# A change to a kernel

A Trainium2 kernel in raw Bass. Each change is traced through the code before it is run; then its result is given, and at the end why.

## The inputs

The reference program's inputs, by name, type and shape:

~~~text
x: float32 [16, 128, 1024]
ctx_4096: float32 [16, 128, 1024]
mask_SxS2_bk0: bool [128, 128]
L0_xattn_w_q: float32 [1024, 1024]
L0_xattn_w_k: float32 [256, 1024]
L0_xattn_w_v: float32 [256, 1024]
L0_xattn_w_out: float32 [1024, 1024]
L0_ffn_w12: float32 [2048, 1024]
L0_ffn_b12: float32 [2048]
L0_ffn_w3: float32 [1024, 1024]
L0_ffn_b3: float32 [1024]
~~~

## The kernel

This version passes the check below. Parts that the changes do not touch are left out, as marked.

~~~python
from contextlib import ExitStack
from itertools import accumulate
import concourse.bass as bass
from concourse import mybir
F32 = mybir.dt.float32
F16 = mybir.dt.float16
BF16 = mybir.dt.bfloat16
U32 = mybir.dt.uint32
U8 = mybir.dt.uint8
ALU = mybir.AluOpType
ACT = mybir.ActivationFunctionType
AX_X = mybir.AxisListType.X
P = 128
D = 1024
KC = D // P
SEQ = 128
HEADS, GROUPS, DH = 32, 8, 32
HPG = HEADS // GROUPS
KV = GROUPS * DH
TOK = 16 * SEQ
U = 2
AB = U * SEQ
# ... lines 23 to 28 left out
HALF = 512
EPS = 1e-5
VW = DH + 1
EXPONENT = 0x7F800000
MASKED = -(2.0 ** 100)
HUGE = 2.0 ** 126
XN_SCALE = 2.0 ** 8
W_SCALE = 2.0 ** 13
Q_FACTOR = 2.0 ** -13 * DH ** -0.5
KV_FACTOR = 2.0 ** -20
# ... lines 39 to 41 left out
C_FFN = 2.0 ** -26
STACKED = 16 * 3
NG = GROUPS * NB
# ... lines 45 to 50 stand in the diff
SECOND_Q = {0: 1, 1: 3, 2: 5, 5: 6, 6: 7}
SECOND_K = {3: 0, 4: 1}
LAST = 7
# ... lines 54 to 118 left out
def dense_order():
    n = [("x", r, h) for r in range(2) for h in range(2)]
    n += [("q", 0, m) for m in range(GROUPS)] + [("k", 0, b) for b in range(2)]
    n += [("x", r, h) for r in range(2, 4) for h in range(2)] + [("v", 0, u) for u in range(U)]
    for t in range(1, NB + 1):
        for s in range(STEPS):
            g, name, (tile, tile2) = GROUPS * (t - 1) + s, top_at(t, s), x_tiles(t, s)
            if name:
                n.append(("turn", name))
            if first_unit(t, s):
                n.append(first_unit(t, s))
            if tile is not None:
# ... lines 131 to 137 stand in the diff
            if second_unit(t, s):
                n.append(second_unit(t, s))
            if t == NB and s in H_AT:
# ... lines 141 to 143 left out
    for s in (8, 9, 10):
        n += [("h", 0, H_AT[s], 0), ("a", NG - 11 + s), ("h", 0, H_AT[s], 1)]
# ... lines 146 to 162 left out
def done(*key):
    return DENSE[key] + 1
# ... lines 165 to 195 left out
    return 2 * (f - PLAIN) + pair
def row_low_of(d):
# ... lines 198 to 203 stand in the diff
def hi_count(*key):
    return HIGHS.index(key) + 1
def xattn_ffn(nc, x, ctx_t, mask, wq_t, wk_t, wv_t, wo_t, w12_t, b12_t, w3_t, b3_row, out):
    x_rows = x.rearrange("(r p) d -> r p d", p=P)
    out_rows = out.rearrange("(r p) d -> r p d", p=P)
    x1_dram = nc.dram_tensor("x1_scratch", (TOK, D), F32, kind="Internal").ap()
    x1_rows = x1_dram.rearrange("(r p) d -> r p d", p=P)
    q_dram = nc.dram_tensor("q_scratch", (2, 2, 2, P, 4 * AB), F16, kind="Internal").ap()
    ws_dram = nc.dram_tensor("w_scratch", (SUMS, P, 2 * HALF), F16, kind="Internal").ap()
    k_dram = nc.dram_tensor("k_scratch", (2, 2, 2, P, AB), F16, kind="Internal").ap()
    with ExitStack() as stack:
        def sb(name, shape, dt):
            return stack.enter_context(nc.sbuf_tensor(name, shape, dt))
        def sem(name):
            return stack.enter_context(nc.semaphore(name))
        KB = 512
# ... lines 220 to 222 left out
        arena_attn = sb("arena_attn", [P, 67 * KB], F16)
        def part(arena, at, size, dt=F16):
            v = arena[:, at * KB:(at + size) * KB]
            return v if dt is F16 else v.bitcast(dt)
# ... lines 227 to 237 left out
        neg_max = words[:, 440:456].rearrange("p (r h) -> p r h", r=2)
# ... lines 239 to 262 left out
        prob_t = part(arena_attn, 32, 8).rearrange("p (r u s j n) -> p r u s j n", r=2, u=U, s=2, j=HPG)
# ... lines 264 to 268 left out
        attn_t = part(arena_attn, 48, RING).rearrange("p (g s n) -> p g s n", g=RING, s=2)
        y_split = part(arena_attn, 48, 8).rearrange("p (r s d) -> p r s d", r=2, s=2)
        q_split = part(arena_attn, 48, 14).rearrange("p (j s d) -> p j s d", j=NP, s=2)
        yq = [part(arena_out, 16, 16).rearrange("p (j s c n) -> p j s c n", j=4, s=2, c=4),
              part(arena_rows, 0, 12).rearrange("p (j s c n) -> p j s c n", j=3, s=2, c=4)]
        y_late = part(arena_attn, 0, 8, F32).rearrange("p (r d) -> p r d", r=2)
        y_next = part(arena_rows, 0, 8, F32).rearrange("p (r d) -> p r d", r=2)
        raw = [part(arena_rows, 8 * r, 8, F32).rearrange("p (m h n) -> p m h n", m=2, h=2) for r in range(2)]
        w_sum = [part(arena_rows, 36, 2, F32), part(arena_rows, 38, 2, F32), part(arena_attn, 65, 2, F32)]
        y_sum = [part(arena_rows, 36, 2, F32), part(arena_rows, 38, 2, F32), part(arena_rows, 12, 2, F32)]
# ... lines 279 to 284 stand in the diff
        v_low = sb("v_low", [P, 2, U, GROUPS, DH], F16)
        stage = [part(arena_attn, at, 2).rearrange("p (s n) -> p s n", s=2) for at in (56, 58, 60)]
        stage.append(v_low.rearrange("p r u g w -> p (r u g w)").rearrange("p (s n) -> p s n", s=2))
        stage.append(v_high.rearrange("p r u g w -> p (r u g w)")[:, 0:2 * HALF].rearrange("p (s n) -> p s n", s=2))
        q_in = [part(arena_attn, at, 8, F32) for at in (8, 16, 24, 32)]
        k_in, v_in = part(arena_attn, 40, 8, F32), part(arena_attn, 48, 8, F32)
        wo_late = [look, part(arena_rows, 32, 8, F32)]
        mask_u8 = arena_attn[:, 57 * KB:57 * KB + SEQ // 2].bitcast(U8)
# ... lines 293 to 308 left out
        B_SCORE, B_SPARE = (stack.enter_context(nc.psum_tensor(name, [P, U * HALF], F32))
                            for name in ("bank_score", "bank_spare"))
        B_AV = stack.enter_context(nc.psum_tensor("bank_av", [P, HALF], F32))
        B_DENSE = [stack.enter_context(nc.psum_tensor(f"bank_dense{r}", [P, HALF], F32)) for r in range(3)]
        B_ROTATE = [*(b[:, :] for b in B_DENSE), B_SPARE[:, 0:HALF], B_SPARE[:, HALF:]]
        def bank(*key):
# ... lines 315 to 320 stand in the diff
        def normalised(r):
            if r in SHIFTED:
                return s_scaled, SHIFTED.index(r) + 1
            return s_norm, r + 1 - (len(SHIFTED) if r >= SHIFTED.stop else 0)
        def taken(name):
            if name in FIRST_TOPS:
                return s_taken, FIRST_TOPS.index(name) + 1
            return s_dread, done("spread", name)
        def scale(name, of=0):
# ... lines 330 to 389 left out
        s_dense, s_dhi, s_dread = sem("dense_done"), sem("dense_hi_done"), sem("dense_read")
# ... lines 391 to 394 left out
        s_score, s_neg, s_exp = sem("score_done"), sem("neg_max_done"), sem("exp_done")
        s_phi, s_plo = sem("prob_hi_done"), sem("first_prob_split_done")
# ... lines 397 to 402 stand in the diff
        s_chain = sem("vector_chain")
        s_const, s_const3 = sem("ffn_consts_done"), sem("ffn_out_consts_done")
# ... lines 405 to 409 left out
        def _(sp):
            def load_tile(r):
# ... lines 412 to 416 left out
                if late_tile(r) and f < PLAIN:
                    sp.wait_ge(s_dense, done("h", f - 1, MC - 1, 1))
# ... lines 419 to 426 left out
                elif r >= 2:
                    sp.wait_ge(s_dense, done("x", r - 2, 1))
                sp.dma_start(row_tile(r), x_rows[r] if n < 0 else x1_rows[n]).then_inc(loaded(r)[0], 16)
            def turn_tile(r):
                n = r - 2 * NB - FT
                sp.wait_ge(s_rsplit, n + 1)
                sp.wait_ge(s_dense, done("o", NB - 1, 3))
                sp.dma_start_transpose(turned_tile(r).rearrange("p s c n -> p (s c) n"),
                                       y_split[:, r % 2].rearrange("p s d -> p (s d)")).then_inc(s_turn[r % 2], 16)
            def turn_part(f, pair, part):
# ... lines 437 to 440 left out
                elif j0 < 4:
                    sp.wait_ge(s_dense, done("h", PLAIN - 1, MC - 1, 1))
                else:
                    sp.wait_ge(s_wsum, SUMS)
                dst = yq[j0 // 4][:, j0 % 4:(j1 - 1) % 4 + 1, :, :, P * pair:P * pair + P]
# ... lines 446 to 473 left out
            def store_out(f):
                for u in range(FT):
                    sp.wait_ge(s_dread, done("y", f, FT + u))
                    sp.dma_start(out_rows[FT * f + u], y_res[:, u]).then_inc(s_out[u], 16)
            def load_y_res(f):
                for u in range(FT):
                    if f:
                        sp.wait_ge(s_out[u], 16 * f)
                    else:
                        sp.wait_ge(s_dense, done("o", NB - 1, 3))
# ... lines 484 to 488 left out
            def spill_q(t, half):
                if t >= 2:
                    sp.wait_ge(s_qst[half], STACKED * (t - 1))
                sp.wait_ge(s_dread, done("q", t, 4 * half + 3))
# ... lines 493 to 502 left out
            def spill_k(t, b):
                if t >= 2:
                    sp.wait_ge(s_kst[b], STACKED * (t - 1))
                sp.wait_ge(s_dread, done("k", t, b))
                sp.dma_start(k_dram[t % 2, b].rearrange("s p n -> p s n"), k_part[:, :, b]).then_inc(s_kw[b], 16)
            def stack_k(t, b):
# ... lines 509 to 511 left out
                for r, piece in ((0, 0), (1, 0), (2, 1)):
                    sp.dma_start(k_stack[DH * r:DH * r + DH, b],
                                 k_dram[t % 2, b, piece].rearrange("(g d) n -> d g n", g=4)).then_inc(s_kst[b], 16)
            def turn_prob(g):
                sp.wait_ge(s_plo, plo_count(g))
                if g >= PLO_ALONE:
                    sp.wait_ge(s_plo2, g + 1 - PLO_ALONE)
                if g >= 2:
                    sp.wait_ge(s_av, g - 1)
                sp.dma_start_transpose(prob_t[:, g % 2].rearrange("p u s j n -> p (u s j) n"),
                                       p_split[:, g % 2].rearrange("p u s n -> p (u s n)"))\
                    .then_inc(s_pturn[g % 2], 16)
            def load_x_res(b, u):
                if b:
                    sp.wait_ge(s_x1[u], 16 * b)
# ... lines 527 to 529 left out
            def store_x1(b, u):
                sp.wait_ge(s_dread, done("o", b, 2 * u + 1))
                sp.dma_start(x1_rows[2 * b + u], x_res[:, u]).then_inc(s_x1[u], 16)
            def load_w12(m, *key):
                sp.wait_ge(s_dense, done(*key))
# ... lines 535 to 616 left out
            turn_prob(NG - 1)
            load_x_res(NB - 1, 1)
            for k in range(2):
                sp.wait_ge(s_score, NG)
                sp.dma_start(w3_in[k], w3_t[k]).then_inc(s_w3load[k], 16)
            sp.wait_ge(s_plo, plo_count(NG - 1))
            sp.wait_ge(s_plo2, NG - PLO_ALONE)
            sp.dma_start(late, w12_t[7]).then_inc(s_late, 16)
            for k in range(2, 4):
                sp.wait_ge(s_av, NG)
                sp.dma_start(w3_in[k], w3_t[k]).then_inc(s_w3load[k], 16)
            store_x1(NB - 1, 0)
            sp.wait_ge(s_x1[0], 16 * NB)
            sp.dma_start(b3_all, b3_row.broadcast_to([P, D])).then_inc(s_b3, 16)
            store_x1(NB - 1, 1)
            load_y_res(0)
# ... lines 633 to 645 left out
            for f in range(PLAIN - 1, NF):
# ... lines 647 to 661 left out
                else:
                    for q in range(8):
                        h, u = q // FT, q % FT
                        sp.wait_ge(s_dread, done("y", f, q))
# ... lines 666 to 673 left out
        def _(pool):
            chain, free = [0], {}
            def split(src, hi, lo, by, buf, ready, n):
# ... lines 677 to 681 left out
                pool.tensor_tensor(buf, src, spread, ALU.mult).then_inc(s_pool, 1)
# ... lines 683 to 685 left out
                pool.tensor_tensor(lo, buf, hi, ALU.subtract).then_inc(ready, 1)
# ... lines 687 to 691 left out
            def root(r):
                pool.wait_ge(s_var, r + 1)
                ins = pool.tensor_tensor(rstd[:, r % 2:r % 2 + 1], var_scaled[:, r % 2:r % 2 + 1], minus_half[:, :], ALU.pow)
                if r not in SHIFTED:
                    ins.then_inc(s_rstd, 1)
                    return
                n = SHIFTED.index(r) + 1
                ins.then_inc(s_root, 1)
                pool.wait_ge(s_root, n)
                pool.tensor_tensor(shift[:, r % 2:r % 2 + 1], neg_mean[:, r % 2:r % 2 + 1], rstd[:, r % 2:r % 2 + 1],
                                   ALU.mult).then_inc(s_shift, 1)
            def split_ctx(t, pieces=range(4)):
                pool.wait_ge(*taken(f"ctx{t}" if t else "q45_ctx0"))
                if t:
                    pool.wait_ge(s_dense, done("v", t - 1, 1))
                split_in_place(ctx_next, ctx, scale(f"ctx{t}"), "temp", s_ctx, 4 * t, pieces)
            def split_wo(n, k, pieces=range(4)):
                pool.wait_ge(s_dread, done("spread", "o"))
                split_in_place(wo_in[k] if k < 2 else wo_late[k - 2], wo[:, k], scale("o", k), "temp", s_wo, 4 * n, pieces)
            def split_w12(n, m, pieces=range(4)):
                pool.wait_ge(s_dread, done("spread", "w_in"))
                pool.wait_ge(s_w12load[m], 16)
                split_in_place(w12_in[m], w12[:, m], scale("w_in", m), "temp", s_w12, 4 * n, pieces)
            def split_w3(k):
                pool.wait_ge(s_dread, done("spread", "w_out"))
                pool.wait_ge(s_w3load[k], 16)
                split_in_place(w3_in[k], w3[:, k], scale("w_out", k), "late", s_w3, 4 * k)
            pool.memset(ident[:, :], 0.0).then_inc(s_ident, 1)
            pool.wait_ge(s_ident, 1)
# ... lines 721 to 726 stand in the diff
                root(r)
            pool.memset(v_high[:, :, :, :, DH:DH + 1], 1.0).then_inc(s_vinit, 1)
            pool.wait_ge(*taken("q23"))
            for i in range(2):
                at = slice(HALF * i, HALF * i + HALF)
                split(q_in[1][:, D + HALF * i:D + HALF * i + HALF], wq[:, 3, 0].rearrange("p c o -> p (c o)")[:, at],
                      wq[:, 3, 1].rearrange("p c o -> p (c o)")[:, at], scale("q23", 1), "temp", s_q3, i + 1)
# ... lines 734 to 736 left out
            def prob_lo(g):
                pool.wait_ge(s_phi, g + 1)
# ... lines 739 to 749 stand in the diff
                        split_wo(s // 2 - 1, WO_ORDER[s // 2 - 1], halves[s % 2])
                    if t < NB - 1 and s in (2, 3):
# ... lines 752 to 758 left out
            prob_lo(NG - 1)
            for k in range(4):
                split_w3(k)
            def add(dst, first, second, sign, ready):
                pool.tensor_tensor(dst, first, second, ALU.add if sign > 0 else ALU.subtract).then_inc(ready, 1)
            def weight_sums(c0, c1):
                for c in range(c0, c1):
# ... lines 766 to 778 left out
                    else:
                        pool.wait_ge(s_score, NG)
# ... lines 781 to 797 left out
            def with_b3(f):
                pool.wait_ge(s_yres, 64 * (f + 1))
                for u in range(FT):
                    ins = pool.tensor_tensor(y_res[:, u], y_res[:, u], b3_all, ALU.add)
# ... lines 802 to 822 left out
        def _(act):
# ... lines 824 to 854 left out
            def part_hi(f, pair):
                n = row_pair(f, pair)
                act.wait_ge(*normalised(2 * NB + FT * f + 2 * pair + 1))
                for j in range(NP):
# ... lines 859 to 872 left out
                    act.activation(q_split[:, j, 0], src, ACT.Copy).then_inc(s_qhi, 1)
            def sums_hi(c0, c1):
                for c in range(c0, c1):
                    if c == 0:
                        act.wait_ge(s_dense, done("o", NB - 1, 3))
# ... lines 878 to 880 left out
                    act.activation(stage[c % STAGES][:, 0], w_sum[c % 3], ACT.Copy, scale=sum_scale(c)).then_inc(s_uhi, 1)
            def keep(v):
# ... lines 883 to 887 left out
                act.activation(kept[v % 2], seven(v, 0), ACT.Copy).then_inc(s_kept, 1)
            def unit_silu(f, p, n):
                m = p + 4 * n
                act.wait_ge(s_mixed, NP * later_unit(f, 2 * p) + 6 + n)
                act.activation(both[:, 0, n], both[:, 0, n], ACT.Silu, bias=b12[:, m:m + 1], scale=c_hid[:, m:m + 1])\
                   .then_inc(s_silu, 1)
            def unit_hid_hi(f, p, n):
                m = p + 4 * n
                act.wait_ge(s_gated, MC * f + 2 * p + n + 1)
                if p == 0 and n == 0:
                    act.wait_ge(s_dense, done("y", f - 1, 7))
                act.activation(hid[:, 0, m], both[:, 1, n], ACT.Copy, scale=hid_scale[:, m:m + 1]).then_inc(s_hhi, 1)
            def x_hi(r, h):
                act.wait_ge(s_dense, done("x", r, h))
# ... lines 902 to 907 stand in the diff
                act.activation(attn_t[:, g % RING, 0], bank("a", g)[:, 0:AB], ACT.Copy).then_inc(s_dhi, 1)
            def q_hi(t, m):
                if m % 4 == 0 and t:
                    act.wait_ge(s_qw[m // 4], 16 * t)
                act.wait_ge(s_dense, done("q", t, m))
                act.activation(q_part[:, m // 4, 0, m % 4], bank("q", t, m)[:, 0:AB], ACT.Copy, scale=Q_FACTOR)\
                   .then_inc(s_dhi, 1)
            def k_hi(t, b):
                if t:
                    act.wait_ge(s_kw[b], 16 * t)
                act.wait_ge(s_dense, done("k", t, b))
                act.activation(k_part[:, 0, b], bank("k", t, b)[:, 0:AB], ACT.Copy, scale=KV_FACTOR).then_inc(s_dhi, 1)
            def v_hi(t, u):
                if u == 0 and t >= 2:
                    act.wait_ge(s_av, GROUPS * (t - 1))
                act.wait_ge(s_dense, done("v", t, u))
                act.activation(v_high[:, t % 2, u, :, 0:DH],
                               bank("v", t, u)[:, 0:KV].rearrange("p (g w) -> p g w", g=GROUPS), ACT.Copy,
                               scale=KV_FACTOR).then_inc(s_dhi, 1)
            def exps(g, u):
                act.wait_ge(s_neg, U * g + u + 1)
# ... lines 929 to 938 stand in the diff
            def silus(f, m):
                n = MC * f + m
                act.wait_ge(s_dense, done("h", f, m, 0))
# ... lines 942 to 947 left out
                act.activation(silu[:, m % 2], bank("h", f, m, 0)[:, :], ACT.Silu, bias=b12[:, m:m + 1],
                               scale=c_hid[:, m:m + 1]).then_inc(s_silu, 1)
            def hid_hi(f, m):
                act.wait_ge(s_gated, MC * f + m + 1)
                if f and m == 0:
                    act.wait_ge(s_dense, done("y", f - 1, 7))
                act.activation(hid[:, 0, m], gated[:, m % 2], ACT.Copy, scale=hid_scale[:, m:m + 1]).then_inc(s_hhi, 1)
            def late_hi():
                act.wait_ge(s_late, 16)
                act.wait_ge(s_w12, 28)
                act.wait_ge(s_dense, done("a", NG - 1))
# ... lines 959 to 1005 left out
            def scale_rows(r):
                act.wait_ge(s_shift, SHIFTED.index(r) + 1)
                act.activation(row_tile(r), row_tile(r), ACT.Identity, bias=shift[:, r % 2:r % 2 + 1],
                               scale=rstd[:, r % 2:r % 2 + 1]).then_inc(s_scaled, 1)
# ... lines 1010 to 1082 left out
        def _(pe):
            order = [0]
            def begin(*key):
                n, last = DENSE[key], BANKS[DENSE[key]][1]
                assert n == order[0], (key, n, order[0])
                order[0] += 1
                if last is not None:
                    pe.wait_ge(s_dread, last + 1)
                elif n in FIVE:
                    pe.wait_ge(*taken("v"))
                return bank(*key)
            def turn_top(name, *signals):
# ... lines 1095 to 1098 left out
                dst, ready = (first_top[name], s_top) if first else (begin("turn", name), s_dense)
                pe.transpose(dst[0:k, 0:P], w_max[:, at:at + k], ident[:, :]).then_inc(ready, 1)
            def spread_top(name):
# ... lines 1102 to 1104 left out
                dst, ready = (first_top[name][:, P:], s_top) if first else (begin("spread", name), s_dense)
                pe.matmul(dst[:, 0:2 * k], ones[0:k, :], diag[0:k, :, 0:k], start=True, stop=True).then_inc(ready, 1)
            def product(dst, lhs, rhs, before=None, chunks=range(KC)):
                for c in chunks:
                    if before:
                        before(c)
                    for n, (a, b) in enumerate(((0, 0), (0, 1), (1, 0))):
                        ins = pe.matmul(dst, lhs(a, c), rhs(b, c), start=(c == chunks[0] and n == 0),
                                        stop=(c == chunks[-1] and n == 2))
                ins.then_inc(s_dense, 1)
            def turn_x(r, h):
                if h == 0:
                    pe.wait_ge(*normalised(r))
                dst = begin("x", r, h)
                for c in range(4):
                    ins = pe.transpose(dst[:, P * c:P * c + P], row_tile(r)[:, P * (4 * h + c):P * (4 * h + c) + P],
# ... lines 1121 to 1127 stand in the diff
                ins.then_inc(s_dense, 1)
            def q_proj(t, m):
                if t == 0 and m == 3:
                    pe.wait_ge(s_q3, 2)
                elif t == 0:
                    pe.wait_ge(s_wlo, split_count(f"q{m}"))
                if m == 0:
                    pe.wait_ge(s_dread, done("x", 2 * t + 1, 1))
                dst = begin("q", t, m)
                product(dst[:, 0:AB], lambda s, c: wq[:, m, s, c], lambda s, c: xn[:, s, c])
            def k_proj(t, b):
# ... lines 1139 to 1143 left out
                dst = begin("k", t, b)
                product(dst[:, 0:AB], lambda s, c: wk[:, s, c, P * b:P * b + P], lambda s, c: ctx[:, c // 2, s, c % 2],
                        ctx_piece)
            def v_proj(t, u):
                if t == 0:
                    pe.wait_ge(s_wlo, split_count("v"))
                dst = begin("v", t, u)
                product(dst[:, 0:KV], lambda s, c: ctx[:, c // 2, s, c % 2, P * u:P * u + P], lambda s, c: wv[:, s, c])
            def scores(g):
# ... lines 1153 to 1158 left out
                if g >= 1:
                    pe.wait_ge(s_neg, U * g)
                for u in range(U):
                    for j in range(HPG):
                        ins = pe.matmul(B_SCORE[:, HALF * u + SEQ * j:HALF * u + SEQ * j + SEQ],
                                        q_stack[0:3 * DH, m // 4, j, m % 4, SEQ * u:SEQ * u + SEQ],
                                        k_stack[0:3 * DH, m // 4, m % 4, SEQ * u:SEQ * u + SEQ],
                                        start=True, stop=True)
                ins.then_inc(s_score, 1)
            def weigh(g):
                a, m = g // GROUPS, g % GROUPS
# ... lines 1170 to 1179 stand in the diff
                        pe.matmul(B_AV[:, at:at + VW], prob_t[:, g % 2, u, 0, j], v_high[:, a % 2, u, m],
                                  start=True, stop=False)
                        pe.matmul(B_AV[:, at:at + DH], prob_t[:, g % 2, u, 0, j], v_low[:, a % 2, u, m],
                                  start=False, stop=False)
                        ins = pe.matmul(B_AV[:, at:at + VW], prob_t[:, g % 2, u, 1, j], v_high[:, a % 2, u, m],
                                        start=False, stop=True)
                ins.then_inc(s_av, 1)
# ... lines 1187 to 1193 stand in the diff
                    pe.wait_ge(s_wlo, split_count("o"))
                dst = begin("o", b, q)
                product(dst[:, :].rearrange("p (k o) -> p k o", k=2),
                        lambda s, c: attn_t[:, (GROUPS * b + c) % RING, s, P * u:P * u + P],
                        lambda s, c: wo[:, 2 * h:2 * h + 2, c // 2, s, c % 2])
            def hidden(f, m, k):
                if f == 0 and m < 7:
                    pe.wait_ge(s_w12, 4 * W12_ORDER.index(m) + 2 * k + 2)
                elif k == 0 and f == 0:
                    pe.wait_ge(s_wlo, split_count("late"))
                if m == 0 and k == 0 and f == 0:
                    pe.wait_ge(s_dread, done("x", 2 * NB + FT - 1, 1))
# ... lines 1206 to 1208 left out
                dst = begin("h", f, m, k)
                product(dst[:, :], lambda s, c: w12[:, m, 2 * k + c // 4, s, c % 4],
                        lambda s, c: yn[f % 2][:, s, c])
            def ffn_out(f, q):
# ... lines 1213 to 1221 left out
                dst = begin("y", f, q)
                product(dst[:, :].rearrange("p (k o) -> p k o", k=2), lambda s, c: hid[:, s, c, P * u:P * u + P],
                        lambda s, c: w3[:, 2 * h:2 * h + 2, c // 2, s, c % 2], last_hidden, chunks)
            def seven_products(f, i):
                v = later_unit(f, i)
                for j in range(NP):
                    for part, (j0, _) in enumerate(PARTS):
# ... lines 1229 to 1231 left out
                        n = NSUM * v + j - 2
                        pe.wait_ge(s_slot[n % SLOTS], 16 * (n // SLOTS + 1))
# ... lines 1234 to 1240 stand in the diff
                        pe.wait_ge(s_mixed, NP * (last // NP) + FREED[last % NP])
                    weights, rows = weights_of(v, j), rows_of(j)
                    for c in range(4):
                        for n, (a, b) in enumerate(((0, 0), (0, 1), (1, 0))):
                            ins = pe.matmul(seven(v, j), weights[:, a, P * c:P * c + P], rows[:, b, c],
                                            start=(c == 0 and n == 0), stop=(c == 3 and n == 2))
                    ins.then_inc(s_seven, 1)
# ... lines 1248 to 1295 left out
            for t in range(1, NB + 1):
                for s in range(STEPS):
                    g, name, (tile, tile2) = GROUPS * (t - 1) + s, top_at(t, s), x_tiles(t, s)
# ... lines 1299 to 1301 left out
                    elif name:
                        turn_top(name, (s_max, max_count(name)))
                    unit(first_unit(t, s))
                    if tile is not None:
                        turn_x(tile, 0)
# ... lines 1307 to 1313 stand in the diff
                        turn_x(tile2, 1)
                    unit(second_unit(t, s))
                    if t == NB and s in H_AT:
# ... lines 1317 to 1323 stand in the diff
                turn_attn(NG - 11 + s)
                if s < 10:
                    weigh(NG + s - 10)
# ... lines 1327 to 1345 left out
        def _(dve):
            links = [0]
            def link(ins):
                ins.then_inc(s_chain, 1)
                links[0] += 1
                dve.wait_ge(s_chain, links[0])
            def gather_top(name):
# ... lines 1353 to 1356 left out
                else:
                    dve.wait_ge(s_dense, done("turn", name))
                    ins = dve.tensor_reduce(top[0:k, 0:1], bank("turn", name)[0:k, 0:P], AX_X, ALU.max)
                    ins.then_inc(s_dread, 1)
                    dve.wait_ge(s_dread, done("turn", name))
                if name == "b12":
                    dve.tensor_copy(diag[0:1, 0:2, 0:1], top[0:1, 0:1].rearrange("p (a b) -> p a b", a=1)
                                    .broadcast_to([1, 2, 1])).then_inc(s_diag, 1)
# ... lines 1365 to 1411 left out
            def o_low(i):
                if i == 0:
                    dve.wait_ge(s_whi, split_count("o"))
                ins = dve.scalar_tensor_tensor(out=wo[:, 2, i, 1].rearrange("p c o -> p (c o)"),
# ... lines 1416 to 1426 left out
            def row_stats(r):
                src = row_tile(r)
                dve.wait_ge(*loaded(r))
                for h in range(2):
                    ins = dve.bn_stats(stats[:, h, :], src[:, HALF * h:HALF * h + HALF])
# ... lines 1432 to 1492 left out
            def unit_gate(f, p, n):
# ... lines 1494 to 1496 left out
                dve.scalar_tensor_tensor(out=both[:, 1, n], in0=both[:, 1, n], scalar=b2_scaled[:, m:m + 1],
                                         in1=both[:, 0, n], op0=ALU.add, op1=ALU.mult).then_inc(s_gated, 1)
            def unit_hid_lo(f, p, n):
                m = p + 4 * n
                dve.wait_ge(s_hhi, MC * f + 2 * p + n + 1)
                dve.scalar_tensor_tensor(out=hid[:, 1, m], in0=both[:, 1, n], scalar=hid_scale[:, m:m + 1],
                                         in1=hid[:, 0, m], op0=ALU.mult, op1=ALU.subtract).then_inc(s_hid, 1)
            def x_lo(r, h):
                dst = turned_tile(r)
                dve.wait_ge(s_dhi, hi_count("x", r, h))
                dve.tensor_tensor(dst[:, 1, 4 * h:4 * h + 4], bank("x", r, h)[:, :].rearrange("p (c n) -> p c n", c=4),
                                  dst[:, 0, 4 * h:4 * h + 4], ALU.subtract).then_inc(s_dread, 1)
            def low(dst, src, factor, hi, key):
                dve.wait_ge(s_dhi, hi_count(*key))
                dve.scalar_tensor_tensor(out=dst, in0=src, scalar=factor, in1=hi, op0=ALU.mult, op1=ALU.subtract)\
                   .then_inc(s_dread, 1)
# ... lines 1513 to 1520 left out
            def block_scales(a):
                dve.tensor_scalar(c_neg[:, a % 2], score_base[:, :], w_es[:, 0, col(f"ctx{a}")], -1.0, ALU.mult,
                                  ALU.mult).then_inc(s_scales, 1)
                dve.wait_ge(s_scales, a + 1)
            def mask_scores(g):
# ... lines 1526 to 1533 left out
                for h in range(U * HPG):
                    ins = dve.tensor_tensor_reduce(out=e[:, g % 2, h // HPG, SEQ * (h % HPG):SEQ * (h % HPG) + SEQ],
                                                   in0=B_SCORE[:, SEQ * h:SEQ * h + SEQ], in1=mask_add[:, :],
                                                   scale=c_neg[:, a % 2, m:m + 1], scalar=HUGE, op0=ALU.add, op1=ALU.min,
                                                   accum_out=neg_max[:, g % 2, h:h + 1])
                    if h % HPG == HPG - 1:
                        ins.then_inc(s_neg, 1)
            def prob_lo(g):
                n = U if g < PLO_ALONE else 1
# ... lines 1543 to 1557 stand in the diff
            def output_scales(b):
                dve.tensor_scalar(c_out[:, :], out_base[:, :], w_es[:, 0, col(f"ctx{b}")], None, ALU.mult)\
                   .then_inc(s_cout, 1)
                dve.wait_ge(s_cout, b + 1)
            def residual(b, q):
# ... lines 1563 to 1565 left out
                dve.wait_ge(s_dense, done("o", b, q))
                for n in range(2):
                    cols = x_res[:, u, HALF * h + 256 * n:HALF * h + 256 * n + 256]
                    ins = dve.scalar_tensor_tensor(out=cols, in0=bank("o", b, q)[:, 256 * n:256 * n + 256],
                                                   scalar=c_out[:, 2 * h + n:2 * h + n + 1], in1=cols,
                                                   op0=ALU.mult, op1=ALU.add)
                ins.then_inc(s_dread, 1)
            def first_half_read(f, m):
                dve.wait_ge(s_silu, MC * f + m + 1)
                dve.wait_ge(s_dread, done("h", f, m, 0) - 1)
                dve.sem_inc(s_dread, 1)
            def gate(f, m):
                n = MC * f + m
                dve.wait_ge(s_dense, done("h", f, m, 1))
                dve.wait_ge(s_silu, n + 1)
                dve.scalar_tensor_tensor(out=gated[:, m % 2], in0=bank("h", f, m, 1)[:, :], scalar=b2_scaled[:, m:m + 1],
                                         in1=silu[:, m % 2], op0=ALU.add, op1=ALU.mult).then_inc(s_gated, 1)
                dve.wait_ge(s_gated, n + 1)
                dve.sem_inc(s_dread, 1)
            def hid_lo(f, m):
                dve.wait_ge(s_hhi, MC * f + m + 1)
                dve.scalar_tensor_tensor(out=hid[:, 1, m], in0=gated[:, m % 2], scalar=hid_scale[:, m:m + 1],
                                         in1=hid[:, 0, m], op0=ALU.mult, op1=ALU.subtract).then_inc(s_hid, 1)
# ... lines 1589 to 1604 left out
            def ffn_residual(f, q):
# ... lines 1606 to 1609 left out
                for k in range(2):
                    cols = y_res[:, u, HALF * h + 256 * k:HALF * h + 256 * k + 256]
                    ins = dve.scalar_tensor_tensor(out=cols, in0=bank("y", f, q)[:, 256 * k:256 * k + 256],
# ... lines 1613 to 1666 left out
            dve.tensor_scalar(mask_add[:, :], mask_u8[:, :], -1.0, -MASKED, ALU.add, ALU.mult).then_inc(s_mask_add, 1)
# ... lines 1668 to 1682 left out
            for t in range(1, NB + 1):
# ... lines 1684 to 1690 left out
                for s in range(STEPS):
# ... lines 1692 to 1703 left out
                        x_lo(tile, 0)
                        x_lo(tile, 1)
                    if t == NB and s in H_AT:
# ... lines 1707 to 1712 stand in the diff
                        max_of(look_at(t, s), look, s_look, look_count(look_at(t, s)))
                    if look_at(t, s) == "w7":
                        in_pairs()
# ... lines 1716 to 1759 left out
            for u in range(FT):
                ins = dve.tensor_tensor(y_res[:, u], y_res[:, u], b3_all, ALU.add)
# ... lines 1762 to 1845 left out
~~~

## The check

Each version is built for the chip and then run in the instruction-level simulator with its race detector on. The run must end, and the outputs must be finite and agree with the reference within bounds. A version can fail by a data race, a semaphore race, a deadlock, NaN or inf, wrong values, a read of memory that it has not written, or a refusal by the build. The simulator fills memory that was never written with NaN and refuses most reads of bytes that still belong to an earlier tile.

## Change 1, to the kernel above

~~~diff
--- before.py
+++ after.py
@@ -45,6 +45,8 @@
 RING = 11
 PLO_ALONE = 11
 PLO_AWAY = range(12, 48)
+NORMED = range(8, 48)
+P_SCALE = 2.0 ** 14
 STEPS = GROUPS
 FIRST_Q = {0: 0, 1: 2, 2: 4}
 FIRST_O = {3: 0, 4: 1, 5: 2, 6: 3}
@@ -131,7 +133,7 @@
                 n += [("x", tile, 0), ("x", tile, 1)]
             if t == NB and s in H_AT:
                 n.append(("h", 0, H_AT[s], 0))
-            if g >= 3:
+            if g >= 3 and g - 3 not in NORMED:
                 n.append(("a", g - 3))
             if tile2 is not None:
                 n += [("x", tile2, 0), ("x", tile2, 1)]
@@ -198,6 +200,14 @@
     return NP * (d // NSUM) + RIGHT.index(d % NSUM) + 1
 def later_unit(f, i):
     return UNITS * (f - PLAIN) + i
+def by_vector(g):
+    return g in NORMED and g % GROUPS < 2
+def by_pool(g):
+    return g in NORMED and g % GROUPS >= 2
+def normed_count(g, kind=lambda n: n in NORMED):
+    return sum(kind(n) for n in range(g + 1))
+def divided_count(g):
+    return g + 1 - normed_count(g)
 def plo_count(g):
     return sum(n not in PLO_AWAY for n in range(g + 1))
 SHIFTED = range(4, 2 * NB + FT)
@@ -279,6 +289,10 @@
         both = part(arena_attn, 0, 8, F32).rearrange("p (k m n) -> p k m n", k=2, m=2)
         terms = part(arena_attn, 62, 5, F32).rearrange("p (r n) -> p r n", r=5)
         kept, with_6, with_5, with_7 = [terms[:, 0], terms[:, 1]], terms[:, 2], terms[:, 3], terms[:, 4]
+        p_sum = part(arena_attn, 59, 1, F32)[:, 0:2 * U * HPG].rearrange("p (r u j) -> p r u j", r=2, u=U)
+        inv_pool = part(arena_attn, 60, 1, F32)[:, 0:U * HPG].rearrange("p (u j) -> p u j", u=U)
+        minus_one = part(arena_attn, 62, 1, F32)[:, 0:1]
+        inv_vector = part(arena_attn, 61, 1, F32)[:, 0:U * HPG].rearrange("p (u j) -> p u j", u=U)
         k_stack = part(arena_attn, 63, 4).rearrange("p (b g n) -> p b g n", b=2, g=4)
         temp_late = part(arena_attn, 63, 2, F32)
         v_high = sb("v_high", [P, 2, U, GROUPS, VW], F16)
@@ -315,6 +329,8 @@
             return B_ROTATE[BANKS[DENSE[key]][0]]
         first_top = {"q01": B_AV[:, :], "q23": B_SCORE[:, 0:HALF], "q45_ctx0": B_SCORE[:, HALF:],
                      "q67_k": B_SPARE[:, 0:HALF], "v": B_SPARE[:, HALF:], "ctx1": B_AV[:, :]}
+        def av_half(g):
+            return B_AV[:, AB * (g % 2):AB * (g % 2) + AB]
         def col(name, of=None):
             at, k = COL[name]
             return slice(at, at + k) if of is None else slice(at + of, at + of + 1)
@@ -397,6 +413,10 @@
         s_plo2 = sem("second_prob_split_done")
         s_pturn = [sem("even_prob_turned"), sem("odd_prob_turned")]
         s_av, s_inv, s_avread = sem("av_done"), sem("inv_sum_done"), sem("attn_ready")
+        s_minus_one = sem("minus_one_done")
+        s_pinv, s_pnorm = sem("pool_inv_sum_done"), sem("prob_normed_by_pool")
+        s_vinv, s_vnorm = sem("vector_inv_sum_done"), sem("prob_normed_by_vector")
+        s_ahi, s_alo = sem("normed_attn_hi_done"), sem("normed_attn_lo_done")
         s_scales, s_cout = sem("block_scales_done"), sem("c_out_done")
         s_xres = [sem("x_res_loaded_0"), sem("x_res_loaded_1")]
         s_x1 = [sem("x1_stored_0"), sem("x1_stored_1")]
@@ -721,6 +741,8 @@
             pool.affine_select(out=ident[:, :], in_=ident[:, :], compare_op=ALU.not_equal, fill=1.0, base=0,
                                pattern=[[-1, P]], channel_multiplier=1).then_inc(s_ident, 1)
             pool.memset(minus_half[:, :], -0.5).then_inc(s_ones, 1)
+            pool.memset(minus_one, -1.0).then_inc(s_minus_one, 1)
+            pool.wait_ge(s_minus_one, 1)
             pool.memset(ones[:, :], 1.0).then_inc(s_ones, 1)
             pool.wait_ge(s_ones, 2)
             for r in range(2):
@@ -739,11 +761,26 @@
                 for u in range(0 if g in PLO_AWAY else 1, U):
                     ins = pool.tensor_tensor(p_split[:, g % 2, u, 1], e[:, g % 2, u], p_split[:, g % 2, u, 0], ALU.subtract)
                 ins.then_inc(s_plo2, 1)
+            def norm_prob(g):
+                n = normed_count(g - 1, by_pool)
+                for u in range(U):
+                    pool.wait_ge(s_exp, 2 * g + u + 1)
+                    pool.tensor_scalar(inv_pool[:, u], p_sum[:, g % 2, u], 1 / P_SCALE, None, ALU.mult).then_inc(s_pinv, 1)
+                    pool.wait_ge(s_pinv, 2 * (U * n + u) + 1)
+                    pool.tensor_tensor(inv_pool[:, u], inv_pool[:, u], minus_one.broadcast_to([P, HPG]), ALU.pow)\
+                        .then_inc(s_pinv, 1)
+                    pool.wait_ge(s_pinv, 2 * (U * n + u) + 2)
+                    heads = e[:, g % 2, u].rearrange("p (j n) -> p j n", j=HPG)
+                    ins = pool.tensor_tensor(heads, heads, inv_pool[:, u].rearrange("p (j o) -> p j o", o=1)
+                                             .broadcast_to([P, HPG, SEQ]), ALU.mult)
+                ins.then_inc(s_pnorm, 1)
             halves = range(2), range(2, 4)
             for t in range(1, NB + 1):
                 for s in range(STEPS):
                     if GROUPS * (t - 1) + s > PLO_ALONE:
                         prob_lo(GROUPS * (t - 1) + s - 1)
+                    if by_pool(GROUPS * (t - 1) + s):
+                        norm_prob(GROUPS * (t - 1) + s)
                     if t < NB and s in (0, 1):
                         split_ctx(t, halves[s])
                     if t == 1 and s >= 2:
@@ -902,6 +939,12 @@
                 act.activation(turned_tile(r)[:, 0, 4 * h:4 * h + 4],
                                bank("x", r, h)[:, :].rearrange("p (c n) -> p c n", c=4), ACT.Copy).then_inc(s_dhi, 1)
             def attn_hi(g):
+                if g in NORMED:
+                    act.wait_ge(s_av, g + 1)
+                    if g >= RING:
+                        act.wait_ge(s_dense, done("o", (g - RING) // GROUPS, 3))
+                    act.activation(attn_t[:, g % RING, 0], av_half(g), ACT.Copy, scale=1 / P_SCALE).then_inc(s_ahi, 1)
+                    return
                 act.wait_ge(s_dense, done("a", g))
                 if g >= RING:
                     act.wait_ge(s_dense, done("o", (g - RING) // GROUPS, 3))
@@ -929,10 +972,19 @@
                 for j in range(HPG):
                     h = HPG * u + j
                     head = e[:, g % 2, u, SEQ * j:SEQ * j + SEQ]
-                    ins = act.activation(head, head, ACT.Exp, bias=neg_max[:, g % 2, h:h + 1], scale=-1.0)
+                    if g in NORMED:
+                        ins = act.activation(head, head, ACT.Exp, bias=neg_max[:, g % 2, h:h + 1], scale=-1.0,
+                                             accum_out=p_sum[:, g % 2, u, j:j + 1])
+                    else:
+                        ins = act.activation(head, head, ACT.Exp, bias=neg_max[:, g % 2, h:h + 1], scale=-1.0)
                 ins.then_inc(s_exp, 1)
             def prob_hi(g):
-                act.wait_ge(s_exp, 2 * g + 2)
+                if by_pool(g):
+                    act.wait_ge(s_pnorm, normed_count(g, by_pool))
+                elif by_vector(g):
+                    act.wait_ge(s_vnorm, normed_count(g, by_vector))
+                else:
+                    act.wait_ge(s_exp, 2 * g + 2)
                 if g >= 2:
                     act.wait_ge(s_pturn[g % 2], 16 * (g // 2))
                 act.activation(p_split[:, g % 2, :, 0], e[:, g % 2], ACT.Copy).then_inc(s_phi, 1)
@@ -1121,7 +1173,7 @@
                                        ident[:, :])
                 ins.then_inc(s_dense, 1)
             def turn_attn(g):
-                pe.wait_ge(s_avread, g + 1)
+                pe.wait_ge(s_avread, divided_count(g))
                 dst = begin("a", g)
                 for u in range(U):
                     ins = pe.transpose(dst[:, P * u:P * u + P], attn[:, P * u:P * u + P], ident[:, :])
@@ -1170,10 +1222,23 @@
                 pe.wait_ge(s_pturn[g % 2], 16 * (g // 2 + 1))
                 if m == 0:
                     pe.wait_ge(s_dread, done("v", a, 1))
-                if g:
-                    pe.wait_ge(s_avread, g)
-                else:
+                if g == 0:
                     pe.wait_ge(*taken("ctx1"))
+                if divided_count(g - 1):
+                    pe.wait_ge(s_avread, divided_count(g - 1))
+                before = normed_count(g - 2 if g in NORMED else g - 1)
+                if before:
+                    pe.wait_ge(s_alo, before)
+                if g in NORMED:
+                    terms_of_out = ((v_high, 0), (v_low, 0), (v_high, 1))
+                    for u in range(U):
+                        for n, (v, piece) in enumerate(terms_of_out):
+                            for j in range(HPG):
+                                ins = pe.matmul(av_half(g)[DH * j:DH * j + DH, SEQ * u:SEQ * u + SEQ],
+                                                v[:, a % 2, u, m, 0:DH], prob_t[:, g % 2, u, piece, j],
+                                                start=n == 0, stop=n == 2, tile_position=(0, DH * j))
+                    ins.then_inc(s_av, 1)
+                    return
                 for u in range(U):
                     for j in range(HPG):
                         at = VW * (HPG * u + j)
@@ -1187,7 +1252,10 @@
             def out_proj(b, q):
                 u, h = q // 2, q % 2
                 if q == 0:
-                    pe.wait_ge(s_dread, done("a", GROUPS * b + 7))
+                    if GROUPS * b + 7 in NORMED:
+                        pe.wait_ge(s_alo, normed_count(GROUPS * b + 7))
+                    else:
+                        pe.wait_ge(s_dread, done("a", GROUPS * b + 7))
                 if b == 0 and q == 0:
                     pe.wait_ge(s_wo, 12)
                 elif b == 0 and q == 1:
@@ -1234,7 +1302,7 @@
                     last = NP * v + j - 5
                     if last < 0:
                         pe.wait_ge(s_exp, 2 * NG)
-                        pe.wait_ge(s_avread, NG)
+                        pe.wait_ge(s_avread, divided_count(NG - 1))
                     elif last % NP == 0:
                         pe.wait_ge(s_kept, last // NP + 1)
                     else:
@@ -1307,7 +1375,9 @@
                         turn_x(tile, 1)
                     if t == NB and s in H_AT:
                         hidden(0, H_AT[s], 0)
-                    if g >= 3:
+                    if g >= 3 and g - 3 in NORMED:
+                        weigh(g - 3)
+                    elif g >= 3:
                         turn_attn(g - 3)
                     if tile2 is not None:
                         turn_x(tile2, 0)
@@ -1317,7 +1387,7 @@
                         hidden(0, H_AT[s], 1)
                     if name:
                         spread_top(name)
-                    if g >= 2:
+                    if g >= 2 and g - 2 not in NORMED:
                         weigh(g - 2)
             for s in (8, 9, 10):
                 hidden(0, H_AT[s], 0)
@@ -1543,15 +1613,33 @@
                 dve.wait_ge(s_phi, g + 1)
                 dve.tensor_tensor(p_split[:, g % 2, 0:n, 1], e[:, g % 2, 0:n], p_split[:, g % 2, 0:n, 0], ALU.subtract)\
                    .then_inc(s_plo, 1)
+            def norm_prob(g):
+                n = normed_count(g - 1, by_vector)
+                for u in range(U):
+                    dve.wait_ge(s_exp, 2 * g + u + 1)
+                    dve.reciprocal(inv_vector[:, u], p_sum[:, g % 2, u]).then_inc(s_vinv, 1)
+                    dve.wait_ge(s_vinv, U * n + u + 1)
+                    heads = e[:, g % 2, u].rearrange("p (j n) -> p j n", j=HPG)
+                    ins = dve.scalar_tensor_tensor(out=heads, in0=heads, scalar=P_SCALE,
+                                                   in1=inv_vector[:, u].rearrange("p (j o) -> p j o", o=1)
+                                                   .broadcast_to([P, HPG, SEQ]), op0=ALU.mult, op1=ALU.mult)
+                ins.then_inc(s_vnorm, 1)
             def divide(g):
+                if g in NORMED:
+                    return
                 av = B_AV[:, 0:VW * U * HPG].rearrange("p (h w) -> p h w", w=VW)
                 dve.wait_ge(s_av, g + 1)
                 dve.reciprocal(inv_sum[:, :].rearrange("p (h o) -> p h o", o=1), av[:, :, DH:DH + 1]).then_inc(s_inv, 1)
-                dve.wait_ge(s_inv, g + 1)
+                dve.wait_ge(s_inv, divided_count(g))
                 dve.tensor_tensor(attn.rearrange("p (h w) -> p h w", w=DH), av[:, :, 0:DH],
                                   inv_sum[:, :].rearrange("p (h o) -> p h o", o=1).broadcast_to([P, U * HPG, DH]),
                                   ALU.mult).then_inc(s_avread, 1)
             def attn_lo(g):
+                if g in NORMED:
+                    dve.wait_ge(s_ahi, normed_count(g))
+                    dve.scalar_tensor_tensor(out=attn_t[:, g % RING, 1], in0=av_half(g), scalar=1 / P_SCALE,
+                                             in1=attn_t[:, g % RING, 0], op0=ALU.mult, op1=ALU.subtract).then_inc(s_alo, 1)
+                    return
                 dve.wait_ge(s_dhi, hi_count("a", g))
                 dve.tensor_tensor(attn_t[:, g % RING, 1], bank("a", g)[:, 0:AB], attn_t[:, g % RING, 0], ALU.subtract)\
                    .then_inc(s_dread, 1)
@@ -1707,6 +1795,8 @@
                         first_half_read(0, H_AT[s])
                     if g >= 3:
                         attn_lo(g - 3)
+                    if by_vector(g):
+                        norm_prob(g)
                     if t < NB - 1 and s == 5:
                         max_of(f"ctx{t + 1}", ctx_next, s_ctxload, 16 * t + 32)
                     if look_at(t, s):
~~~

### Trace

1. Hunks in order.
- Constants `NORMED = range(8, 48)` and `P_SCALE`.
- `dense_order` drops ("a", g) for normed g.
- New predicates and counts.
- `p_sum`, `inv_pool`, `inv_vector`, `minus_one` sit in arena_attn at 59 to 62.
- `av_half(g)` gives 256 of B_AV's 512 columns.
- Seven semaphores are added.
- Pool gains a memset and `norm_prob`.
- ACT changes `attn_hi`, `exps` with `accum_out`, and `prob_hi`.
- PE changes `turn_attn`, `weigh`, `out_proj`, `seven_products` and the step loop.
- DVE gains `norm_prob` and changes `divide` and `attn_lo`.

2. Are the new SBUF places free? `attn_t` covers units 48 to 59 (RING = 11) and `k_stack` covers 63 to 67, so 59 to 62 lie between them. `stage` (58 to 62) is first written after `act.wait_ge(s_dense, done("o", NB - 1, 3))`, past every use. `kept` at 62 is written from seven-products, after the attention. The aliases printed do not clash. The line `pool.wait_ge(s_minus_one, 1)` puts `minus_one`'s write before its first use. Some arena views are left out.

3. Pool counts. For g = 8 and 9, `by_pool` is false. For g = 10, n = 0: u = 0 waits s_pinv 1 and 2, u = 1 waits 3 and 4, and s_pnorm becomes 1. `prob_hi(10)` waits `normed_count(10, by_pool)` = 1. For g = 11, n = 1 and the waits run 5 to 8. For g = 47, n = 29 and s_pnorm becomes 30. Both reads after writes on Pool have a wait on their producer, which the Trainium skill's GPSIMD page asks for across cores. All operands are SBUF.

4. DVE counts. For g = 8, n = 0: s_vinv is 1, then 2, and s_vnorm is 1. For g = 9 the waits are 3 and 4. For g = 16, n = 2. `divide` uses `divided_count(g)`: 8 at g = 7, and 9 at g = 48. These agree with one increment per plain group.

5. Is `p_sum[:, g % 2]` overwritten too early? exps(g) follows prob_hi(g-2) on ACT if program order is by group. prob_hi(g-2) waits for the normalisation that reads the old sum. The ACT main loop is left out, so its exact place is not claimed.

6. Range. Pool forms sum / 2^14 and raises it to -1. DVE forms e * 2^14 / sum. Probabilities become at most 16384, within fp16, and the low part is a small residual. ACT and DVE both undo the factor with `1 / P_SCALE`. Values are right.

7. Shape of the new product. The stationary operand is `v[:, a % 2, u, m, 0:DH]`, 128 x 32, and the moving one is `prob_t`, 128 x 128. The output is partitions 32j to 32j+31 by 128 columns. Partition 32j+d and column 128u+n match what `turn_attn` produced. The tile position (0, 32j) matches the output's start partition.

8. Does `start=n == 0` wipe a partial sum? For u = 0, each quadrant j sees n = 0, 1, 2 before u = 1 begins. The u = 1 start clears bits of the bank x quadrant, not data, and u = 0 is already complete there. No accumulating sum is lost, nor is the finished other half.

9. Transition in. Step 9 ends with weigh(7). Step 10 has turn_attn(7) and skips weigh(8). Step 11 runs weigh(8) with `s_avread` at 8, so divide(7) is finished. `before` is normed_count(6) = 0. weigh(9) has before = 0 and weigh(10) has before = 1.

10. Transition out. Step 50 issues weigh(47), and at its end weigh(48), which is plain and uses `normed_count(47)` = 40, so attn_lo(47) has finished. That wait needs ACT attn_hi(47) and DVE attn_lo(47), fed by the already issued weigh(47). No cycle shows in the printed lines.

11. A middle trip, g = 21. PE waits `s_alo` for normed_count(19) = 12, which is attn_lo(19). It then writes `av_half(21)`, columns 256 to 511. The readers of group 20 are ACT `attn_hi(20)` and DVE `attn_lo(20)` on columns 0 to 255. attn_lo(20) raises s_alo to 13, which weigh(21) does not await. Do both halves share a bank? `bank_av` is [P, HALF] F32: 512 x 4 = 2048 bytes, exactly one bank. The normed output spans all four quadrants and the readers take all 128 partitions.

12. Does another wait order those accesses? `s_avread` stays at 8 for every normed g. `s_pturn` for 21 rests on prob_hi(21), prob_lo(21) and `turn_prob`, none of which waits for attn_lo(20). `begin` waits only for the previous reader of a rotating bank; there are five such banks and B_AV is not one. `scores` waits for mask_scores of an earlier group. Its place against attn_lo on DVE lies in lines left out, as do the ACT order and some PE units. None of these waits orders attn_hi(20) or attn_lo(20) before weigh(21).

13. Disjoint columns do not excuse it. The Trainium skill's PSUM page says two engines on one bank and quadrant at the same time collide, whichever bytes each touches, and that the guard must be by bank and quadrant. The old `pe.wait_ge(s_avread, g)` waited for group g-1; the new rule deliberately waits for g-2.

14. Remaining places. `out_proj(1, 0)` waits s_alo 8, which is attn_lo(15). `out_proj(5, 0)` waits 40. `seven_products` waits a smaller s_avread, but PE has passed earlier out_proj waits on s_alo by then. `v_hi` still waits on s_av; the delayed weigh(8(t-1)-1) comes at s = 2 of block t. DVE `norm_prob` could lock if ACT ran prob_hi(g) before attn_hi(g-3), and those lines are left out.

15. Weighing. Arithmetic, counts and transitions hold. The one fault found is the shared bank: PE may write one half of B_AV while ACT or DVE reads the other. It recurs for most normed groups and depends on no value. Doubt remains over hidden lines that might order it indirectly. The forecast is a PSUM bank conflict.

Verdict before the run: it fails with a data race (chance of passing: 42 in 100).

### Result

The version failed with a data race.

~~~text
PsumBankConflict: PSUM bank conflict (core 0): PE WRITE(bank_av) and the earlier DVE READ(bank_av) both use PSUM bank 4, partitions 0-31, and nothing orders them: the earlier instruction is DVE instruction #418 and engine PE is only synchronized with DVE instructions through #414.
Prior Instruction I-14083 : DVE TensorScalarPtr wait:S[normed_attn_hi_done]>=2 out=[dt.float16@arena_attn_set+29440:[[34304, 128], [1, 256]]] in=[dt.float32@bank_av_set+256:[[512, 128], [1, 256]], 0.00006103515625, dt.float16@arena_attn_set+29184:[[34304, 128], [1, 256]]] op0=AluOpType.mult reverse0=False op1=AluOpType.subtract reverse1=False apply_transpose=False is_tensor_scalar_addr=False is_scalar_tensor_tensor=True is_tensor_tensor_scan=False negate_second_output=False  update:S[normed_attn_lo_done]++1
Current Instruction I-5825 :  PE Matmult wait:S[normed_attn_lo_done]>=1 out=[dt.float32@bank_av_set:[[512, 32], [1, 128]]] in=[dt.float16@arena_attn_set+16384:[[34304, 128], [1, 128]], dt.float16@v_high_set+594:[[1056, 128], [1, 32]]] start_tensor_calc=True stop_tensor_calc=False tile_size=(128, 32) tile_position=(0, 0) 
~~~

## Trying a fix

Steps 11 to 13 name it: `weigh(10)` awaits `normed_attn_lo_done` >= 1, while `attn_lo(9)`, behind `normed_attn_hi_done` >= 2, still reads `bank_av` at +256. No spare bank is printed, so the repair must wait for group g-1 in both branches.

~~~diff
--- before.py
+++ after.py
@@ -1227,5 +1227,5 @@
                 if divided_count(g - 1):
                     pe.wait_ge(s_avread, divided_count(g - 1))
-                before = normed_count(g - 2 if g in NORMED else g - 1)
+                before = normed_count(g - 1)
                 if before:
                     pe.wait_ge(s_alo, before)
~~~

`weigh(10)` now waits for count 2, raised by `attn_lo(9)`, which itself follows `attn_hi(9)`; both readers of `bank_av` are then finished. DVE issues `attn_lo(9)` at step 12, PE `weigh(10)` at step 13, so no cycle shows. The counts hold at 8 and 48 too. The risk is a tighter chain through left-out ACT lines, or a later race in the arena that this fault hid. Chance of passing: 82 in 100.

The patched version passed the check.

The run confirms that waiting for group g-1 clears the conflict with no deadlock; the patched version was not run on a chip. It cures the fault and gives up the overlap: PE no longer writes one half of `B_AV` while the other is read. "must wait for group g-1 in both branches" is too strong: a rotating bank taken by `begin` may also do, and the plain branch already waited for g-1.

## Why change 1 failed

The deciding rule is the Trainium skill's PSUM page: the guard is by bank and quadrant, and disjoint columns do not lift it. Before the change `pe.wait_ge(s_avread, g)` protected these lines, since of the attention steps only `divide` read `B_AV`.

A chip would be harmed if the two overlapped: that page reports `PSUM_COLLISION` with wrong reads. The ACT read in `attn_hi(9)` was likely unordered too (not run).

The trace in hindsight. The forecast was right, by the right cause. Steps 11 to 13 decided it; their example used groups 20 and 21 where the message shows 9 and 10, and step 9 had already found the decisive wait, "weigh(10) has before = 1".

False: step 2, "`stage` (58 to 62)". The places printed are 56, 58 and 60, each of size 2, so 56 to 62; this does not affect the failure.

The failing run settles step 12's doubt for this pair: no left-out line orders them. Steps 2, 5, 10, 12 and 14 leaned on left-out lines or orders. The patched version ran to its end, so the lock that step 14 feared around `norm_prob` does not occur there. No second fault showed.

To carry over. When a change double-buffers a PSUM tensor by halves and relaxes the wait from the previous group to the one before, add up the bytes: halves inside one 2 KiB bank on the same quadrants still need the previous group's readers finished before PE writes.
